# A change to a kernel

A Trainium2 kernel in raw Bass. Each change is traced through the code before it is run; then its result is given, and at the end why.

## The inputs

From the reference program:

~~~python
kernel_name = 'mk_adaln_d2_jaxref_r8_d7e0b1'
~~~

The reference program's inputs, by name, type and shape:

~~~text
L0_attn_x: float32 [1, 2048, 128]
L0_attn_W_q: float32 [128, 128]
L0_attn_W_dkv: float32 [128, 32]
L0_attn_W_uk: float32 [32, 128]
L0_attn_W_uv: float32 [32, 128]
L0_attn_W_o: float32 [128, 128]
L0_attn_ln_gamma: float32 [32]
L0_attn_ln_beta: float32 [32]
L0_ffn_Wr: float32 [8, 128]
L0_ffn_W1: float32 [8, 128, 512]
L0_ffn_W2: float32 [8, 512, 128]
L0_c: float32 [1, 128]
L0_wmod: float32 [128, 768]
L1_attn_Wq: float32 [16, 8, 8]
L1_attn_Wk: float32 [16, 8, 8]
L1_attn_Wv: float32 [16, 8, 8]
L1_attn_Wo: float32 [128, 128]
L1_ffn_gate_w: float32 [8, 128]
L1_ffn_expert_gate: float32 [8, 352, 128]
L1_ffn_expert_up: float32 [8, 352, 128]
L1_ffn_expert_down: float32 [8, 128, 352]
L1_ffn_shared_gate: float32 [352, 128]
L1_ffn_shared_up: float32 [352, 128]
L1_ffn_shared_down: float32 [128, 352]
L1_c: float32 [1, 128]
L1_wmod: float32 [128, 768]
~~~

## The kernel

This version passes the check below. Parts that the changes do not touch are left out, as marked.

~~~python
import numpy as np
import concourse.bass as bass
from concourse import mybir
# ... lines 4 to 9 stand in the diff
I32 = mybir.dt.int32
ACT = mybir.ActivationFunctionType
AX = mybir.AxisListType
P = 128
T = 2048
D = 128
H, HD = 16, 8
TILES = T // P
CH = 512
NC4 = T // CH
TPC = CH // P
LAT = 32
E8 = 8
FF0, FF1 = 512, 352
EPS = 1e-5
NEG = -1e30
SCALE = float(1 / np.sqrt(np.float32(HD)))
# ... lines 27 to 29 left out
MXBUF = 3
RTILES1 = 2 * T // P + E8 - 1
SLOTS = RTILES1 + 1
ROWS1 = SLOTS * P
F16 = mybir.dt.float16
C_ID, C_MN, C_MT, C_UP, C_BD, C_I8, C_IT, C_TH, C_IL, C_TK, C_TR, C_W = 0, 128, 256, 384, 512, 640, 648, 688, 704, 832, 864, 904
# ... lines 36 to 61 left out
def max_order():
    tiles = [m for g, Q in UNITS for m in max_tiles(g, Q)]
    at = [i for i, m in enumerate(tiles) if paired(m)]
# ... lines 65 to 77 left out
def schedule():
    base = max_order()
# ... lines 80 to 83 left out
    back = .13
    ready = [1e9] * NU
    free = [0.0] * MXBUF
# ... lines 87 to 168 left out
ORDER, ROT, _ = schedule()
# ... lines 170 to 180 left out
        self.sem, self.value = sem, 0
# ... lines 182 to 184 left out
def open_first(nc, m, dram):
    with ExitStack() as ctx:
        sb = lambda n, s, d=F32: ctx.enter_context(nc.sbuf_tensor(n, s, d))
        free_q, free_k = (t[1][:].bitcast(F32).rearrange("p j t -> p (j t)") for t in (m.QS, m.KS))
        xn, hT = free_q[:, 0:T].rearrange("p (b d) -> p b d", d=D), free_q[:, T:2 * T]
# ... lines 190 to 197 left out
        ln = LayerNorm(nc, ctx, m, 0, xn)
        parts, bank = m.parts, m.bank
# ... lines 200 to 204 left out
        silu_done, bc_done, cols_ready, rows_ready, rows_out = (m.sem(n) for n in ("silu_done", "bc_done", "cols_ready", "rows_ready", "rows_out"))
        gates, modc_ready, weights_ready = Count(m.sem("gates_chain")), Count(m.sem("modc_ready")), m.sem("weights_ready")
# ... lines 207 to 222 left out
        with nc.Block() as block:
# ... lines 224 to 252 left out
            def _(pe):
                def turn(c):
                    if c >= 2:
                        pe.wait_ge(ht_ready, c - 1)
                    ln.wait_chunk(pe, c)
                    for t4 in range(TPC):
                        mm = pe.transpose(bank[1 + c % 2][:, t4 * P:(t4 + 1) * P], xn[:, c * TPC + t4], m.consts[:, C_ID:C_ID + P])
                    mm.then_inc(turned, 1)
# ... lines 261 to 325 left out
            def _(act):
# ... lines 327 to 339 left out
                def split(n):
                    hi(n)
                    if n:
                        mid(n - 1)
# ... lines 344 to 363 left out
                for c in range(NC4):
                    act.wait_ge(latT_turned, c + 1)
                    act.activation(latT[:, cols(c)], bank[1 + c % 2][0:LAT], ACT.Identity, bias=m.lngb[:, 1:2],
                                   scale=m.lngb[:, 0:1]).then_inc(latT_ready, 1)
# ... lines 368 to 466 left out
            def _(g):
                for z, rows in enumerate((m.KS[0], m.QS[0])):
                    g.memset(rows[64:P].bitcast(F32), 0.).then_inc(pool_set, 1)
                    g.wait_ge(pool_set, z + 1)
                g.memset(m.VS[0][:], 0.).then_inc(pool_set, 1)
                g.wait_ge(pool_set, 3)
                g.memset(m.VS[0][:, :, :, HD:HD + 1], 1.).then_inc(pool_set, 1)
                g.wait_ge(pool_set, 4)
                for n in range(NS + 1):
                    if n < NS and n % 2:
                        add_turned(g, n)
                    if n:
                        i, c = steps[n - 1]
                        g.wait_ge(mid_done, n)
                        g.tensor_tensor(parts[i][:, 2, cols(c)], res[(n - 1) % 2][:], parts[i][:, 1, cols(c)], ALU.subtract).then_inc(lo_done, 1)
# ... lines 482 to 493 left out
class LayerNorm:
    def __init__(self, nc, ctx, m, n, xn):
        self.xn, self.taken = xn, 0
        self.roots = (0, NC4, NC4 + 1, 2 * NC4 + 1)[n]
        sb = lambda name, s: ctx.enter_context(nc.sbuf_tensor(f"{name}_ln{n}", s, F32))
        self.m, self.base = m, n * NC4
# ... lines 500 to 525 left out
    def normalise_on_act(self, act, c):
        act.wait_ge(self.shift_ready, self.shifts + c + 1)
        for b in range(c * TPC, (c + 1) * TPC):
            act.activation(self.xn[:, b], self.m.x[:, b], ACT.Identity, bias=self.shift[:, b:b + 1],
                           scale=self.y[:, b:b + 1]).then_inc(self.xn_ready, 1)
# ... lines 531 to 536 left out
def open_second(nc, m, dram):
    with ExitStack() as ctx:
        sb = lambda name, s, d=F32: ctx.enter_context(nc.sbuf_tensor(f"{name}_pj1", s, d))
        hT, xn, got = sb("hT", [P, T]), sb("xn", [P, TILES, D]), m.back
        res = [sb(f"res{i}", [P, CH]) for i in range(2)]
        ln = LayerNorm(nc, ctx, m, 2, xn)
        parts, bank = m.parts, m.bank
# ... lines 544 to 546 left out
        turned, ht_ready, v_ready, v_out, proj_ready, hi_done, r_done, mid_done, lo_done = (m.sem("pj1_" + k) for k in names)
        product = lambda n: bank[4 + n % 4]
        cols = lambda c: slice(c * CH, (c + 1) * CH)
        with nc.Block() as block:
            @block.sync
            def _(sp):
                clear_shift(sp, m, dram, 0, m.sem("first_in0"))
                for c in range(2):
                    for i in range(2):
                        sp.wait_ge(lo_done, 2 * c + i + 1)
                        store(sp, m, 1, dram, i, cols(c), m.sem(f"stored{c}"))
                    if c == 0:
                        sp.wait_ge(m.sem("stored0"), 16 * 3)
                        load_q(sp, m, 1, dram, 0, cols(0), m.sem("first_in0"))
                        load_k(sp, m, 1, dram, 0, cols(0), m.sem("first_in0"))
                for i in range(2):
                    sp.wait_ge(lo_done, NS - 1 + i)
                    store(sp, m, 1, dram, i, slice(T // 2, T), m.sem("stored2"))
            @block.tensor
            def _(pe):
                def turn(c):
                    ln.wait_chunk(pe, c)
                    if c >= 2:
                        pe.wait_ge(ht_ready, c - 1)
                    for t4 in range(TPC):
                        mm = pe.transpose(bank[c % 2][:, t4 * P:(t4 + 1) * P], xn[:, c * TPC + t4], m.consts[:, C_ID:C_ID + P])
                    mm.then_inc(turned, 1)
# ... lines 574 to 652 left out
            def _(g):
                for n, (i, c) in enumerate(steps):
                    g.wait_ge(mid_done, n + 1)
                    g.tensor_tensor(parts[i][:, 2, cols(c)], res[n % 2][:], parts[i][:, 1, cols(c)], ALU.subtract).then_inc(lo_done, 1)
# ... lines 657 to 680 left out
def load_group(eng, m, L, dram, g, done, before, under_way=2):
# ... lines 682 to 684 left out
    for a in range(3):
        rows = slice(3 * a * HD, 3 * (a + 1) * HD)
# ... lines 687 to 696 left out
def load_rows(sp, m, L, dram, got):
    for c in range(NC4):
        sp.dma_start(got[:, c * TPC:(c + 1) * TPC].rearrange("p b i d -> p b (i d)"),
                     dram[f"eo{L}"][0:2 * T].rearrange("(b p i) d -> p b (i d)", p=P, i=2)[:, c * TPC:(c + 1) * TPC]).then_inc(m.sem(f"rows_back{c}"), 16)
# ... lines 701 to 707 left out
def attention(nc, m, L, dram, weight_loads, ln):
    with ExitStack() as ctx:
        sb = lambda name, s, d=F32: ctx.enter_context(nc.sbuf_tensor(f"{name}_at{L}", s, d))
        QS, KS = m.QS, m.KS
# ... lines 712 to 744 left out
        with nc.Block() as block:
# ... lines 746 to 910 left out
            def _(act):
# ... lines 912 to 928 left out
                for item in ORDER:
                    if item[0] == "rot" and ROT[item[1]][0] == "diff":
                        rectify(item[1])
                    elif item[0] == "scores":
# ... lines 933 to 937 left out
                        act.activation(probs[:, s % 2, 2 * half:2 * half + 2, off:CH], st[half][:, :, off:CH], ACT.Exp,
                                       scale=SCALE).then_inc(exp_done[half], 1)
# ... lines 940 to 943 left out
            def _(v):
                if L == 0:
                    v.sem_inc(mx_free, MXBUF)
                for k, (kind, x) in enumerate(ROT):
# ... lines 948 to 951 left out
                    if kind == "max":
# ... lines 953 to 965 left out
                        if (j, qb, c) == (GH - 1, TPC - 1, Q):
                            v.wait_ge(mx_free, freed(k))
                            v.tensor_reduce(mx[:, u % 4, :], mxp[:, u % 4, :, Q >= 2:Q + 1], AX.X, ALU.max, negate=True).then_inc(max_final, 1)
# ... lines 969 to 981 left out
                    elif kind == "out":
                        xs = m.x[:, x * TPC:(x + 1) * TPC].rearrange("p b d -> p (b d)")
                        v.tensor_tensor(xs, xs, buf[:], ALU.add).then_inc(mx_free, 1)
                        v.wait_ge(mx_free, freed(k))
                        ln.stats(v, x)
                    else:
                        g, Q = UNITS[x]
                        sums = buf[:].rearrange("p (q j c) -> p q j c", j=GH, c=32)
                        v.reciprocal(rec[:, x % 2], sums[:, :, :, HD]).then_inc(rec_ready, 1)
# ... lines 991 to 997 stand in the diff
        S3 = [P, TILES, E8]
        val, eq, cand, sel2, both = (sb(k, S3) for k in "val eq cand sel2 both".split())
        m1, m2, ix, sm, dif, ex = (sb(k, [P, TILES]) for k in "m1 m2 ix sm dif ex".split())
        ohs, ranked = (m.back[:, 12 + 2 * i:14 + 2 * i].rearrange("p b i d -> p (b i d)")[:, 0:2 * TILES * E8].rearrange(
# ... lines 1002 to 1005 left out
        free = m.back[:].rearrange("p b i d -> p (b i d)")
        n32 = TILES * SLOTS
        is_hi, told = (free[:, i * n32:(i + 1) * n32].bitcast(F16).rearrange("p (t s) -> p t s", s=SLOTS) for i in range(2))
# ... lines 1009 to 1014 left out
        xn = m.rows[:, :, 0:D]
        ln.xn = xn
        rows_ready, split_ready, told_ready, lo_ready, found_ready = (m.sem("rt_" + n) for n in "rows split told lo found".split())
        grid = sb("grid", [P, 40, E8])
        turned, ht_ready, logits_ready, counted = (m.sem("rt_" + n) for n in "turned ht logits counted".split())
        both_ready, exp_in, exp_out, token_ready = (m.sem("rt_" + n) for n in "both exp_in exp_out token".split())
        k = m.rt_chain
        s4 = L * NC4
        C = m.consts
# ... lines 1024 to 1029 stand in the diff
                sp.wait_ge(rows_ready, L + 1)
                for c in range(NC4):
# ... lines 1032 to 1037 stand in the diff
                    ln.wait_chunk(pe, c)
                    for t4 in range(TPC):
                        mm = pe.transpose(m.bank[c][:, t4 * P:(t4 + 1) * P], xn[:, c * TPC + t4], C[:, C_ID:C_ID + P])
                    mm.then_inc(turned, 1)
                turn(0)
                for c in range(NC4):
                    if c + 1 < NC4:
                        turn(c + 1)
                    pe.wait_ge(ht_ready, s4 + c + 1)
                    for b in range(c * TPC, (c + 1) * TPC):
                        mm = pe.matmul(m.bank[4][:, b * E8:(b + 1) * E8], hT[:, b * P:(b + 1) * P], m.wr[L], start=True, stop=True)
# ... lines 1049 to 1054 left out
                if shared:
                    shared.second_products(pe)
                pe.wait_ge(told_ready, L + 1)
                for t in range(2 * TILES):
                    if t % 8 == 0:
                        pe.wait_ge(lo_ready, L * 4 + t // 8 + 1)
                    i = t // TILES
                    mm = pe.matmul(m.bank[4][:, 2 * P + i * SLOTS:2 * P + (i + 1) * SLOTS], is_lo[:, t], told[:, t],
                                   start=t % TILES == 0, stop=t % TILES == TILES - 1, skip_group_check=True)
# ... lines 1064 to 1069 stand in the diff
                for c in range(NC4):
                    act.wait_ge(turned, s4 + c + 1)
                    act.activation(hT[:, c * CH:(c + 1) * CH], m.bank[c][:], ACT.Identity, bias=m.modc[:, 4 * L + 2:4 * L + 3],
                                   scale=m.modc[:, 4 * L + 3:4 * L + 4]).then_inc(ht_ready, 1)
                act.wait_ge(exp_in, L + 1)
                if L == 0:
                    act.activation(ex[:], dif[:], ACT.Exp).then_inc(exp_out, 1)
                else:
# ... lines 1078 to 1083 stand in the diff
                for c in range(NC4):
                    ln.normalise(v, c)
                v.memset(ones[:], 1.).then_inc(both_ready, 1)
                v.memset(zero8[:], 0.).then_inc(k.sem, 1)
                v.tensor_copy(m.iota[:], C[:, C_IL:C_IL + P]).then_inc(k.sem, 1)
# ... lines 1089 to 1091 left out
                if L == 1:
                    v.tensor_reduce(m1[:], val[:], AX.X, ALU.max).then_inc(k.sem, 1)
# ... lines 1094 to 1096 left out
                    v.tensor_reduce(sm[:], val[:], AX.X, ALU.add).then_inc(k.sem, 1)
# ... lines 1098 to 1100 left out
                    v.tensor_tensor(val[:], val[:], bc(sm[:]), ALU.mult).then_inc(k.sem, 1)
                    v.wait_ge(k.sem, k.next())
                for src, top, oh in ((val, m1, oh1), (sel2, m2, oh2)):
                    v.tensor_reduce(top[:], src[:], AX.X, ALU.max).then_inc(k.sem, 1)
# ... lines 1105 to 1107 left out
                    v.tensor_tensor(cand[:], eq[:], iota, ALU.mult).then_inc(k.sem, 1)
                    v.wait_ge(k.sem, k.next())
                    v.tensor_reduce(ix[:], cand[:], AX.X, ALU.min).then_inc(k.sem, 1)
# ... lines 1111 to 1113 left out
                    if src is val:
                        v.scalar_tensor_tensor(f2(sel2[:]), f2(oh1), NEG, f2(val[:]), ALU.mult, ALU.add).then_inc(k.sem, 1)
# ... lines 1116 to 1176 left out
                v.tensor_reduce(slot[:], ranked.rearrange("p i b e -> p (i b) e"), AX.X, ALU.add).then_inc(k.sem, 1)
# ... lines 1178 to 1190 left out
                v.tensor_tensor(told, is_hi, C[:, C_TK:C_TK + 2 * TILES].unsqueeze(2).to_broadcast(S32), ALU.mult).then_inc(told_ready, 1)
# ... lines 1192 to 1198 left out
                v.tensor_tensor(filled[:], found[:, 0], found[:, 1], ALU.add).then_inc(k.sem, 1)
                v.tensor_scalar(m.second[:], found[:, 1], 0., None, ALU.is_gt).then_inc(k.sem, 1)
                wait_own(2)
                v.tensor_scalar(m.token[:], filled[:], -1., 0., ALU.add, ALU.max).then_inc(token_ready, 1)
                v.tensor_scalar(empty[:], filled[:], 0., None, ALU.is_equal).then_inc(k.sem, 1)
                v.scalar_tensor_tensor(row[:], filled[:], 2., m.second[:], ALU.mult, ALU.add).then_inc(k.sem, 1)
                wait_own(2)
                v.tensor_tensor(empty[:], empty[:], C[:, C_TR:C_TR + SLOTS], ALU.mult).then_inc(k.sem, 1)
                wait_own()
# ... lines 1208 to 1213 stand in the diff
                    shared.on_pool(g)
                g.wait_ge(m.sem("rt_stored"), 16 * NC4 * (L + 1))
# ... lines 1216 to 1221 stand in the diff
                         in_offset=bass.IndirectOffsetOnAxis(ap=m.token[:, n:n + 1], axis=0)).then_inc(m.sem(f"f{L}_taken{e}"), 16)
def put(g, m, L, dram, n, rows, done):
    g.indirect_dma_start(out=dram[f"eo{L}"], out_offset=bass.IndirectOffsetOnAxis(ap=m.dest[:, n:n + 1], axis=0),
                         in_=rows, in_offset=None).then_inc(done, 16)
class SharedExpert:
    ON_POOL = 9
    def __init__(self, m, gw, uw, dw):
        self.m, self.gw, self.uw, self.dw = m, gw, uw, dw
        free = [q[:].bitcast(F32).rearrange("p j t -> p (j t)") for q in m.QS]
        self.hid = [free[0][:, 3 * i * CH:3 * (i + 1) * CH].rearrange("p (f t) -> p f t", f=3) for i in range(2)]
        self.sg = [free[0][:, (6 + i) * CH:(7 + i) * CH] for i in range(2)]
        self.up = [free[1][:, i * CH:(i + 1) * CH] for i in range(2)]
        (self.gu_ready, self.silu_done, self.up_out, self.pool_hid, self.dve_hid, self.down_ready, self.x_done, self.folded) = (
            m.sem("sh_" + n) for n in "gu silu up_out pool_hid dve_hid down x folded".split())
# ... lines 1236 to 1240 left out
    def gate_up(self, pe, n):
        m, S = self.m, E8
        c, f = divmod(n, 3)
        o, w = BLOCKS1[f]
        if n - 2 >= self.ON_POOL:
            self.wait_hidden(pe, n - 2)
        elif n >= 2:
            pe.wait_ge(self.up_out, n - 1)
        for z, wt in enumerate((self.gw, self.uw)):
            mm = pe.matmul(m.bank[2 * (n % 2) + z][0:w], wt[:, S, o:o + w], m.hT[:, c * CH:(c + 1) * CH], start=True, stop=True)
        mm.then_inc(self.gu_ready, 1)
    def down(self, pe, c):
        m, S = self.m, E8
        if c == 0:
            pe.wait_ge(self.folded, 1)
        if c >= 2:
            pe.wait_ge(self.x_done, c - 1)
        self.wait_hidden(pe, 3 * c + 2)
        for t4 in range(TPC):
            for f, (o, w) in enumerate(BLOCKS1):
                mm = pe.matmul(m.bank[7 - c % 2][:, t4 * P:(t4 + 1) * P], self.hid[c % 2][0:w, f, t4 * P:(t4 + 1) * P],
                               self.dw[0:w, S, f], start=f == 0, stop=f == 2)
        mm.then_inc(self.down_ready, 1)
# ... lines 1264 to 1280 left out
    def on_act(self, act):
        for n in range(3 * NC4):
            w = BLOCKS1[n % 3][1]
            if n >= 2:
                self.wait_hidden(act, n - 2)
            act.wait_ge(self.gu_ready, n + 1)
            act.activation(self.sg[n % 2][0:w], self.m.bank[2 * (n % 2)][0:w], ACT.Silu).then_inc(self.silu_done, 1)
            if n < self.ON_POOL:
                act.copy(self.up[n % 2][0:w], self.m.bank[2 * (n % 2) + 1][0:w]).then_inc(self.up_out, 1)
    def on_pool(self, g):
        down = self.dw[:, E8]
        g.tensor_tensor(down, down, self.m.gates[:, 3:4, :].to_broadcast([P, 3, D]), ALU.mult).then_inc(self.folded, 1)
        for n in range(self.ON_POOL):
            c, f = divmod(n, 3)
            w = BLOCKS1[f][1]
            if c >= 2 and f == 0:
                g.wait_ge(self.down_ready, c - 1)
            g.wait_ge(self.silu_done, n + 1)
            g.wait_ge(self.up_out, n + 1)
            g.tensor_tensor(self.hid[c % 2][0:w, f], self.up[n % 2][0:w], self.sg[n % 2][0:w], ALU.mult).then_inc(self.pool_hid, 1)
    def add(self, v, c):
        v.wait_ge(self.down_ready, c + 1)
        xs = self.m.x[:, c * TPC:(c + 1) * TPC].rearrange("p b d -> p (b d)")
        v.tensor_tensor(xs, xs, self.m.bank[7 - c % 2][:], ALU.add).then_inc(self.x_done, 1)
        v.wait_ge(self.x_done, c + 1)
    def on_vector(self, v):
        def hidden(n):
            c, f = divmod(n, 3)
            w = BLOCKS1[f][1]
            if f == 0:
                v.wait_ge(self.down_ready, c - 1)
            v.wait_ge(self.silu_done, n + 1)
            v.tensor_tensor(self.hid[c % 2][0:w, f], self.m.bank[2 * (n % 2) + 1][0:w], self.sg[n % 2][0:w], ALU.mult).then_inc(self.dve_hid, 1)
        self.add(v, 0)
        self.add(v, 1)
        hidden(9)
        self.add(v, 2)
# ... lines 1318 to 1546 stand in the diff
        added, written = m.sem("cb_added"), m.sem("cb_written")
        with nc.Block() as block:
            @block.vector
            def _(v):
                for c in range(NC4):
                    add_rows(v, m, 1, c, got)
            @block.sync
            def _(sp):
                for c in range(NC4):
                    sp.wait_ge(added, (NC4 + c + 1) * 2)
                    sp.dma_start(out[0].rearrange("(b p) d -> p b d", p=P)[:, c * TPC:(c + 1) * TPC], m.x[:, c * TPC:(c + 1) * TPC]).then_inc(written, 16)
                sp.wait_ge(written, 16 * NC4)
class Memory:
    def __init__(self, nc, ctx):
        sb = lambda n, s, d=F32: ctx.enter_context(nc.sbuf_tensor(n, s, d))
        self.sems = {}
        self.new_sem = lambda n: ctx.enter_context(nc.semaphore(n))
        self.x, self.vall = sb("x", [P, TILES, D]), sb("vall", [P, TILES, D])
        self.QS = [sb(f"qs{p}", [P, GH, T], BF) for p in range(2)]
        self.KS = [sb(f"ks{p}", [P, GH, T], BF) for p in range(2)]
        self.VS = [sb(f"vs{p}", [P, TILES, GH, 32]) for p in range(2)]
        self.weights = sb("weights", [P, max(2 * E8 * FF0, (E8 + 1) * (2 * FF1 + 3 * D))])
        self.parts = [self.weights[:, 3 * i * T // 2:3 * (i + 1) * T // 2].bitcast(BF).rearrange("p (a t) -> p a t", a=3) for i in range(2)]
        self.pack, self.lpack = sb("pack_sb", [P, W_PACK]), sb("lpack_sb", [LAT, 2 * D + 2])
        at = {}
# ... lines 1572 to 1574 left out
        self.consts, self.wq, self.wdkv = at["consts"], at["wq0"], at["wdkv"]
# ... lines 1576 to 1580 left out
        self.modc, self.gates = sb("modc", [P, 8]), sb("gates", [P, 4, D])
        self.iota = sb("iota", [P, P], F16)
        self.token, self.dest, self.second = sb("token", [P, SLOTS], U32), sb("dest", [P, SLOTS], U32), sb("second", [P, SLOTS])
        self.tile_expert = sb("tile_expert", [P, 40], I32)
# ... lines 1585 to 1587 left out
        self.bank = [self.st[0][:, 0], self.st[0][:, 1], self.st[1][:, 0], self.st[1][:, 1]] + [b[:] for b in self.mxb] + [self.avb[:]]
# ... lines 1589 to 1591 left out
    def sem(self, name):
        if name not in self.sems:
            self.sems[name] = self.new_sem(name)
        return self.sems[name]
def adaln_two_layers(nc, *aps):
    dram = dict(zip(INPUTS, aps))
    out = aps[-1]
    for L in range(2):
# ... lines 1600 to 1603 left out
        dram[f"eo{L}"] = nc.dram_tensor(f"eo{L}", [2 * T + (0, ROWS1)[L], D], F32).ap()
    with ExitStack() as ctx:
        m = Memory(nc, ctx)
        open_first(nc, m, dram)
        for L in range(2):
# ... lines 1609 to 1612 left out
            with ExitStack() as wctx:
                if L == 0:
                    w1 = m.weights[:, 0:E8 * FF0].rearrange("p (e f) -> p e f", f=FF0)
                    w2 = m.weights[:, E8 * FF0:2 * E8 * FF0].rearrange("p (k d) -> p k d", d=D)
                    weight_loads = [(w1[:, e], dram["w1"][e]) for e in range(E8)] + [
                        (w2[:, 4 * e:4 * e + 4], dram["w2"][e].rearrange("(k p) d -> p k d", p=P)) for e in range(E8)]
                else:
                    n1 = (E8 + 1) * FF1
                    gw, uw = (m.weights[:, i * n1:(i + 1) * n1].rearrange("p (e f) -> p e f", f=FF1) for i in range(2))
                    dw = m.weights[:, 2 * n1:2 * n1 + (E8 + 1) * 3 * D].rearrange("p (e k d) -> p e k d", k=3, d=D)
                    weight_loads = [(dst[:, 3 * z:3 * z + 3], dram[key][:, 3 * z:3 * z + 3])
                                    for z in range(3) for dst, key in ((gw, "gw"), (uw, "uw"), (dw, "dw"))]
                m.weights_total += len(weight_loads)
                ln = LayerNorm(nc, lctx, m, 2 * L + 1, None)
                attention(nc, m, L, dram, weight_loads, ln)
                m.back = lctx.enter_context(nc.sbuf_tensor(f"back{L}", [P, TILES, 2, D], F32))
                m.hT = wctx.enter_context(nc.sbuf_tensor(f"hT{L}", [P, T], F32))
# ... lines 1630 to 1640 stand in the diff
    a = {k: np.asarray(v) for k, v in i.items()}
    q = np.arange(P)
    consts = np.zeros((P, C_W), np.float32)
    consts[:, C_ID:C_ID + P] = np.eye(P)
    consts[:, C_MN:C_MN + P] = np.where(q[None, :] <= q[:, None], 0, NEG)
    consts[:, C_MT:C_MT + P] = np.where(q[:, None] <= q[None, :], 0, NEG)
    consts[:, C_UP:C_UP + P] = q[:, None] < q[None, :]
    consts[:, C_BD:C_BD + P] = q[:, None] // HD == q[None, :] // HD
    consts[:, C_I8:C_I8 + E8] = np.arange(E8) - E8
    consts[:, C_IT:C_IT + 40] = np.arange(40)
    consts[:, C_TH:C_TH + TILES] = P * np.arange(TILES)
    consts[:, C_IL:C_IL + P] = np.arange(P)
    consts[:, C_TK:C_TK + 2 * TILES] = np.tile(P * np.arange(TILES), 2)[None, :] + q[:, None] + 1
# ... lines 1654 to 1660 left out
    dw = np.zeros((E8 + 1, 3 * P, D), np.float32)
# ... lines 1662 to 1691 left out
~~~

## The check

Each version is built for the chip and then run in the instruction-level simulator with its race detector on. The run must end, and the outputs must be finite and agree with the reference within bounds. A version can fail by a data race, a semaphore race, a deadlock, NaN or inf, wrong values, a read of memory that it has not written, or a refusal by the build. The simulator fills memory that was never written with NaN and refuses most reads of bytes that still belong to an earlier tile.

## Change 1, to the kernel above

~~~diff
--- before.py
+++ after.py
@@ -4,6 +4,7 @@
 from concourse.alu_op_type import AluOpType as ALU
 from contextlib import ExitStack
 from itertools import accumulate
+from collections import namedtuple
 F32 = mybir.dt.float32
 BF = mybir.dt.bfloat16
 U32 = mybir.dt.uint32
@@ -991,7 +992,7 @@
                         v.wait_ge(rec_ready, UB + x + 1)
                         v.tensor_tensor(att[:, TPC * Q:TPC * Q + TPC, GH * g:GH * g + GH], sums[:, :, :, 0:HD],
                                         rec[:, x % 2].unsqueeze(3).to_broadcast([P, TPC, GH, HD]), ALU.mult).then_inc(mx_free, 1)
-def route(nc, m, L, dram, ln, shared=None):
+def route(nc, m, L, dram, ln, experts, shared=None):
     with ExitStack() as ctx:
         sb = lambda name, s, d=F32: ctx.enter_context(nc.sbuf_tensor(f"{name}_rt{L}", s, d))
         hT = m.hT
@@ -1024,6 +1025,7 @@
         iota = C[:, C_I8:C_I8 + E8].unsqueeze(1).to_broadcast(S3)
         bc = lambda a: a.unsqueeze(2).to_broadcast(S3)
         f2 = lambda a: a.rearrange("p b e -> p (b e)")
+        later = experts(ctx)
         with nc.Block() as block:
             @block.sync
             def _(sp):
@@ -1032,6 +1034,7 @@
                     ln.wait_chunk(sp, c)
                     sp.dma_start(dram[f"table{L}"].rearrange("(b p) d -> p b d", p=P)[:, c * TPC:(c + 1) * TPC],
                                  m.rows[:, c * TPC:(c + 1) * TPC]).then_inc(m.sem("rt_stored"), 16)
+                later.on_sync(sp)
             @block.tensor
             def _(pe):
                 def turn(c):
@@ -1064,6 +1067,7 @@
                 mm.then_inc(found_ready, 1)
                 if shared:
                     shared.last_products(pe)
+                later.on_tensor(pe)
             @block.scalar
             def _(act):
                 ln.take_root(act)
@@ -1078,6 +1082,7 @@
                     act.activation(f2(val[:]), f2(val[:]), ACT.Exp).then_inc(exp_out, 1)
                 if shared:
                     shared.on_act(act)
+                later.on_act(act)
             @block.vector
             def _(v):
                 ln.invert(v)
@@ -1208,6 +1213,7 @@
                 v.scalar_tensor_tensor(m.dest[:], row[:], -2., empty[:], ALU.add, ALU.add).then_inc(m.sem("rt_dest"), 1)
                 if shared:
                     shared.on_vector(v)
+                later.on_vector(v)
             @block.gpsimd
             def _(g):
                 if shared:
@@ -1216,6 +1222,7 @@
                 g.wait_ge(token_ready, L + 1)
                 for n in range(TPC):
                     take(g, m, L, dram, n)
+                later.on_pool(g)
 def take(g, m, L, dram, n):
     e, t4 = (n % 4, 0) if L else (n // TPC, n % TPC)
     g.indirect_dma_start(out=m.got[e][:, t4], out_offset=None, in_=dram[f"table{L}"],
@@ -1318,229 +1325,223 @@
         hidden(10)
         hidden(11)
         self.add(v, 3)
-def experts0(nc, m, dram, w1, w2):
-    with ExitStack() as ctx:
-        sb = lambda name, s, d=F32: ctx.enter_context(nc.sbuf_tensor(f"{name}_f0", s, d))
-        rows, weight = m.got, [sb(f"weight{i}", [P, TPC]) for i in range(2)]
-        hT = [sb(f"hTf{i}", [P, CH]) for i in range(2)]
-        hid = [m.back[:, 8 * i:8 * (i + 1)].rearrange("p b i d -> p (b i d)").rearrange("p (f c) -> p f c", c=CH) for i in range(2)]
-        eo = [m.vall[:, 4 * i:4 * i + 4] for i in range(4)] + [m.hT[:].rearrange("p (b d) -> p b d", d=D)[:, 4 * i:4 * i + 4] for i in range(4)]
-        taken, weighted, stored = [m.sem(f"f0_taken{i}") for i in range(E8)], m.sem("f0_weighted"), m.sem("f0_stored")
-        turned, ht_ready, up_ready, hid_ready, down_ready, eo_ready = (m.sem("f0_" + n) for n in "turned ht up hid down eo".split())
-        FB = FF0 // P
-        bank = m.bank
-        with nc.Block() as block:
-            @block.gpsimd
-            def _(g):
-                for n in range(TPC, E8 * TPC):
-                    take(g, m, 0, dram, n)
-                g.wait_ge(m.sem("rt_dest"), 1)
-                for e in range(E8):
-                    for t4 in range(TPC):
-                        g.wait_ge(eo_ready, e * TPC + t4 + 1)
-                        put(g, m, 0, dram, e * TPC + t4, eo[e][:, t4], stored)
-                g.wait_ge(stored, 16 * TPC * E8)
-            @block.sync
-            def _(sp):
-                sp.wait_ge(stored, 16 * TPC * E8)
-                load_rows(sp, m, 0, dram, m.back)
-            @block.tensor
-            def _(pe):
-                def turn(e):
-                    pe.wait_ge(taken[e], 16 * TPC)
-                    for t4 in range(TPC):
-                        mm = pe.transpose(bank[e % 2][:, t4 * P:(t4 + 1) * P], rows[e][:, t4, 0:D], m.consts[:, C_ID:C_ID + P])
-                    mm.then_inc(turned, 1)
-                turn(0)
-                for e in range(E8):
-                    pe.wait_ge(ht_ready, e + 1)
-                    for f in range(FB):
-                        if e:
-                            pe.wait_ge(hid_ready, (e - 1) * FB + f + 1)
-                        pe.matmul(bank[2 + f][:], w1[:, e, f * P:(f + 1) * P], hT[e % 2][:], start=True, stop=True).then_inc(up_ready, 1)
-                    if e + 1 < E8:
-                        turn(e + 1)
-                    if e >= 2:
-                        pe.wait_ge(eo_ready, (e - 1) * TPC)
-                    for t4 in range(TPC):
-                        for f in range(FB):
-                            if t4 == 0:
-                                pe.wait_ge(hid_ready, e * FB + f + 1)
-                            mm = pe.matmul(bank[6 + e % 2][:, t4 * P:(t4 + 1) * P], hid[e % 2][:, f, t4 * P:(t4 + 1) * P], w2[:, e * FB + f],
-                                           start=f == 0, stop=f == FB - 1)
-                    mm.then_inc(down_ready, 1)
-            @block.scalar
-            def _(act):
-                def modulate(e):
-                    act.wait_ge(turned, e + 1)
-                    act.activation(hT[e % 2][:], bank[e % 2][:], ACT.Identity, bias=m.modc[:, 2:3], scale=m.modc[:, 3:4]).then_inc(ht_ready, 1)
-                modulate(0)
-                for e in range(E8):
-                    for f in range(FB):
-                        if e >= 2 and f == 0:
-                            act.wait_ge(down_ready, e - 1)
-                        act.wait_ge(up_ready, e * FB + f + 1)
-                        act.activation(hid[e % 2][:, f], bank[2 + f][:], ACT.Gelu).then_inc(hid_ready, 1)
-                    if e + 1 < E8:
-                        modulate(e + 1)
-            @block.vector
-            def _(v):
-                def weigh(e):
-                    v.wait_ge(taken[e], 16 * TPC)
-                    w = weight[e % 2][:]
-                    if e >= 2:
-                        v.wait_ge(eo_ready, (e - 1) * TPC)
-                    v.tensor_tensor(w, rows[e][:, :, D + 1], m.second[:, e * TPC:(e + 1) * TPC], ALU.mult).then_inc(weighted, 1)
-                    v.wait_ge(weighted, 2 * e + 1)
-                    v.tensor_tensor(w, w, rows[e][:, :, D], ALU.add).then_inc(weighted, 1)
-                weigh(0)
-                for e in range(E8):
-                    if e + 1 < E8:
-                        weigh(e + 1)
-                    v.wait_ge(weighted, 2 * e + 2)
-                    v.wait_ge(down_ready, e + 1)
-                    for t4 in range(TPC):
-                        v.scalar_tensor_tensor(eo[e][:, t4], bank[6 + e % 2][:, t4 * P:(t4 + 1) * P], weight[e % 2][:, t4:t4 + 1],
-                                               m.gates[:, 1], ALU.mult, ALU.mult).then_inc(eo_ready, 1)
+Engines = namedtuple("Engines", "on_sync on_tensor on_act on_vector on_pool")
+def experts0(nc, m, dram, ctx, w1, w2):
+    sb = lambda name, s, d=F32: ctx.enter_context(nc.sbuf_tensor(f"{name}_f0", s, d))
+    rows, weight = m.got, [sb(f"weight{i}", [P, TPC]) for i in range(2)]
+    hT = [m.weights[:, 2 * E8 * FF0 + i * CH:2 * E8 * FF0 + (i + 1) * CH] for i in range(2)]
+    hid = [m.back[:, 8 * i:8 * (i + 1)].rearrange("p b i d -> p (b i d)").rearrange("p (f c) -> p f c", c=CH) for i in range(2)]
+    eo = [m.vall[:, 4 * i:4 * i + 4] for i in range(4)] + [m.hT[:].rearrange("p (b d) -> p b d", d=D)[:, 4 * i:4 * i + 4] for i in range(4)]
+    taken, weighted, stored = [m.sem(f"f0_taken{i}") for i in range(E8)], m.sem("f0_weighted"), m.sem("f0_stored")
+    turned, ht_ready, up_ready, hid_ready, down_ready, eo_ready = (m.sem("f0_" + n) for n in "turned ht up hid down eo".split())
+    FB = FF0 // P
+    bank = m.bank
+    def on_pool(g):
+        for n in range(TPC, E8 * TPC):
+            take(g, m, 0, dram, n)
+        g.wait_ge(m.sem("rt_dest"), 1)
+        for e in range(E8):
+            for t4 in range(TPC):
+                g.wait_ge(eo_ready, e * TPC + t4 + 1)
+                put(g, m, 0, dram, e * TPC + t4, eo[e][:, t4], stored)
+        g.wait_ge(stored, 16 * TPC * E8)
+    def on_sync(sp):
+        sp.wait_ge(stored, 16 * TPC * E8)
+        load_rows(sp, m, 0, dram, m.back)
+    def on_tensor(pe):
+        def turn(e):
+            pe.wait_ge(taken[e], 16 * TPC)
+            for t4 in range(TPC):
+                mm = pe.transpose(bank[e % 2][:, t4 * P:(t4 + 1) * P], rows[e][:, t4, 0:D], m.consts[:, C_ID:C_ID + P])
+            mm.then_inc(turned, 1)
+        turn(0)
+        for e in range(E8):
+            pe.wait_ge(ht_ready, e + 1)
+            for f in range(FB):
+                if e:
+                    pe.wait_ge(hid_ready, (e - 1) * FB + f + 1)
+                pe.matmul(bank[2 + f][:], w1[:, e, f * P:(f + 1) * P], hT[e % 2][:], start=True, stop=True).then_inc(up_ready, 1)
+            if e + 1 < E8:
+                turn(e + 1)
+            if e >= 2:
+                pe.wait_ge(eo_ready, (e - 1) * TPC)
+            for t4 in range(TPC):
+                for f in range(FB):
+                    if t4 == 0:
+                        pe.wait_ge(hid_ready, e * FB + f + 1)
+                    mm = pe.matmul(bank[6 + e % 2][:, t4 * P:(t4 + 1) * P], hid[e % 2][:, f, t4 * P:(t4 + 1) * P], w2[:, e * FB + f],
+                                   start=f == 0, stop=f == FB - 1)
+            mm.then_inc(down_ready, 1)
+    def on_act(act):
+        def modulate(e):
+            act.wait_ge(turned, e + 1)
+            act.activation(hT[e % 2][:], bank[e % 2][:], ACT.Identity, bias=m.modc[:, 2:3], scale=m.modc[:, 3:4]).then_inc(ht_ready, 1)
+        modulate(0)
+        for e in range(E8):
+            for f in range(FB):
+                if e >= 2 and f == 0:
+                    act.wait_ge(down_ready, e - 1)
+                act.wait_ge(up_ready, e * FB + f + 1)
+                act.activation(hid[e % 2][:, f], bank[2 + f][:], ACT.Gelu).then_inc(hid_ready, 1)
+            if e + 1 < E8:
+                modulate(e + 1)
+    def on_vector(v):
+        def weigh(e):
+            v.wait_ge(taken[e], 16 * TPC)
+            w = weight[e % 2][:]
+            if e >= 2:
+                v.wait_ge(eo_ready, (e - 1) * TPC)
+            v.tensor_tensor(w, rows[e][:, :, D + 1], m.second[:, e * TPC:(e + 1) * TPC], ALU.mult).then_inc(weighted, 1)
+            v.wait_ge(weighted, 2 * e + 1)
+            v.tensor_tensor(w, w, rows[e][:, :, D], ALU.add).then_inc(weighted, 1)
+        weigh(0)
+        for e in range(E8):
+            if e + 1 < E8:
+                weigh(e + 1)
+            v.wait_ge(weighted, 2 * e + 2)
+            v.wait_ge(down_ready, e + 1)
+            for t4 in range(TPC):
+                v.scalar_tensor_tensor(eo[e][:, t4], bank[6 + e % 2][:, t4 * P:(t4 + 1) * P], weight[e % 2][:, t4:t4 + 1],
+                                       m.gates[:, 1], ALU.mult, ALU.mult).then_inc(eo_ready, 1)
+    return Engines(on_sync, on_tensor, on_act, on_vector, on_pool)
 BLOCKS1 = [(0, P), (P, P), (2 * P, FF1 - 2 * P)]
-def experts1(nc, m, dram, gw, uw, dw):
-    with ExitStack() as ctx:
-        sb = lambda name, s, d=F32: ctx.enter_context(nc.sbuf_tensor(f"{name}_f1", s, d))
-        rows, weight = [r[:, 0] for r in m.got], [sb(f"weight{i}", [P, 1]) for i in range(4)]
-        weighted = m.sem("f1_weighted")
-        hT = [sb(f"hTt{i}", [P, P]) for i in range(2)]
-        sg = [sb(f"sg{i}", [P, FF1]) for i in range(2)]
-        hid = [sb(f"hid{i}", [P, FF1]) for i in range(2)]
-        hidT = [sb(f"hidT{i}", [P, 3, P]) for i in range(2)]
-        eo = [sb(f"eo{i}", [P, D]) for i in range(4)]
-        taken, stored = [m.sem(f"f1_taken{i}") for i in range(4)], [m.sem(f"f1_stored{i}") for i in range(4)]
-        (turned, ht_ready, gu_ready, silu_done, hid_ready, hid_turned, hidT_ready, down_ready, eo_ready) = (
-            m.sem("f1_" + n) for n in "turned ht gu silu hid hid_turned hidT down eo".split())
-        G, U, X, O = m.bank[0:2], m.bank[2:4], m.bank[4:6], m.bank[6:8]
-        N, ident = RTILES1, m.consts[:, C_ID:C_ID + P]
-        Q4 = ROWS1 // P // 4
-        with nc.Block() as block:
-            @block.gpsimd
-            def _(g):
-                g.wait_ge(m.sem("rt_dest"), 2)
-                for n in range(4, N + 7):
-                    if n < N:
-                        g.wait_ge(turned, n - 3)
-                        g.wait_ge(weighted, n - 3)
-                        take(g, m, 1, dram, n)
-                    if n >= 7:
-                        g.wait_ge(eo_ready, n - 6)
-                        put(g, m, 1, dram, n - 7, eo[(n - 7) % 4][:], stored[(n - 7) % 4])
-                for z in range(4):
-                    g.wait_ge(stored[z], 16 * len(range(z, N, 4)))
-            @block.sync
-            def _(sp):
-                for z in range(4):
-                    sp.wait_ge(stored[z], 16 * len(range(z, N, 4)))
-                load_rows(sp, m, 1, dram, m.back)
-            @block.tensor
-            def _(pe):
-                expert = lambda n: pe.value_load(m.tile_expert[0:1, bass.ds(n, 1)], min_val=0, max_val=E8 - 1)
-                def turn(z, q):
-                    pe.wait_ge(taken[z], 16 * (q + 1))
-                    pe.transpose(X[z % 2][:, 0:P], rows[z][:, 0:D], ident).then_inc(turned, 1)
-                def gate_up(n, z):
-                    e = expert(n)
-                    pe.wait_ge(ht_ready, n + 1)
-                    pe.matmul(G[z % 2][:, 0:FF1], hT[z % 2][:], gw[:, bass.ds(e, 1), :], start=True, stop=True)
-                    pe.matmul(U[z % 2][:, 0:FF1], hT[z % 2][:], uw[:, bass.ds(e, 1), :], start=True, stop=True).then_inc(gu_ready, 1)
-                def turn_hidden(n, z, later=True):
-                    if later:
-                        pe.wait_ge(ht_ready, n + 3)
-                    pe.wait_ge(hid_ready, n + 1)
-                    for f, (o, w) in enumerate(BLOCKS1):
-                        mm = pe.transpose(X[z % 2][0:w, (f + 1) * P:(f + 2) * P], hid[z % 2][:, o:o + w], ident)
-                    mm.then_inc(hid_turned, 1)
-                def down(n, z, reused=True):
-                    e = expert(n)
-                    if reused:
-                        pe.wait_ge(eo_ready, n - 1)
-                    pe.wait_ge(hidT_ready, n + 1)
-                    for f, (o, w) in enumerate(BLOCKS1):
-                        mm = pe.matmul(O[z % 2][:, 0:P], hidT[z % 2][0:w, f], dw[0:w, bass.ds(e, 1), f], start=f == 0, stop=f == 2)
-                    mm.then_inc(down_ready, 1)
-                turn(0, 0)
-                turn(1, 0)
-                gate_up(0, 0)
-                for n in range(1, 5):
-                    turn((n + 1) % 4, (n + 1) // 4)
-                    gate_up(n, n % 4)
-                    turn_hidden(n - 1, (n - 1) % 4)
-                    if n >= 2:
-                        down(n - 2, (n - 2) % 4, n >= 4)
-                with pe.Fori(1, Q4 - 1) as i:
-                    for z in range(1, 5):
-                        turn((z + 1) % 4, i + (z + 1) // 4)
-                        gate_up(4 * i + z, z % 4)
-                        turn_hidden(4 * i + z - 1, (z - 1) % 4)
-                        down(4 * i + z - 2, (z - 2) % 4)
-                for n in range(4 * Q4 - 3, N):
-                    if n + 1 < N:
-                        turn((n + 1) % 4, (n + 1) // 4)
-                    gate_up(n, n % 4)
-                    turn_hidden(n - 1, (n - 1) % 4, n + 1 < N)
-                    down(n - 2, (n - 2) % 4)
-                turn_hidden(N - 1, (N - 1) % 4, False)
-                down(N - 2, (N - 2) % 4)
-                down(N - 1, (N - 1) % 4)
-            @block.scalar
-            def _(act):
-                def modulate(n, z):
-                    act.wait_ge(turned, n + 1)
-                    act.activation(hT[z % 2][:], X[z % 2][:, 0:P], ACT.Identity, bias=m.modc[:, 6:7], scale=m.modc[:, 7:8]).then_inc(ht_ready, 1)
-                def silu(n, z, reused=True):
-                    if reused:
-                        act.wait_ge(hid_ready, n - 1)
-                    act.wait_ge(gu_ready, n + 1)
-                    act.activation(sg[z % 2][:], G[z % 2][:, 0:FF1], ACT.Silu).then_inc(silu_done, 1)
-                modulate(0, 0)
-                for n in range(4):
-                    modulate(n + 1, n + 1)
-                    silu(n, n, n >= 2)
-                with act.Fori(1, Q4 - 1) as i:
-                    for z in range(4):
-                        modulate(4 * i + z + 1, z + 1)
-                        silu(4 * i + z, z)
-                for n in range(4 * Q4 - 4, N):
-                    if n + 1 < N:
-                        modulate(n + 1, n + 1)
-                    silu(n, n)
-            @block.vector
-            def _(v):
-                def weigh(n):
-                    z = n % 4
-                    if n >= 4:
-                        v.wait_ge(eo_ready, n - 3)
-                    v.wait_ge(taken[z], 16 * (n // 4 + 1))
-                    v.scalar_tensor_tensor(weight[z][:], rows[z][:, D + 1:D + 2], m.second[:, n:n + 1], rows[z][:, D:D + 1],
-                                           ALU.mult, ALU.add).then_inc(weighted, 1)
-                def hidden(n):
-                    v.wait_ge(silu_done, n + 1)
-                    v.tensor_tensor(hid[n % 2][:], U[n % 2][:, 0:FF1], sg[n % 2][:], ALU.mult).then_inc(hid_ready, 1)
-                def hidden_turned(n):
-                    v.wait_ge(hid_turned, n + 1)
-                    v.tensor_copy(hidT[n % 2][:], X[n % 2][:, P:4 * P].rearrange("p (f t) -> p f t", t=P)).then_inc(hidT_ready, 1)
-                def finish(n):
-                    if n >= 4:
-                        v.wait_ge(stored[n % 4], 16 * (n // 4))
-                    v.wait_ge(down_ready, n + 1)
-                    v.wait_ge(weighted, n + 1)
-                    v.scalar_tensor_tensor(eo[n % 4][:], O[n % 2][:, 0:P], weight[n % 4][:], m.gates[:, 3], ALU.mult, ALU.mult).then_inc(eo_ready, 1)
-                weigh(0)
-                for n in range(N + 2):
-                    if n + 1 < N:
-                        weigh(n + 1)
-                    if n < N:
-                        hidden(n)
-                    if 1 <= n <= N:
-                        hidden_turned(n - 1)
-                    if n >= 2:
-                        finish(n - 2)
+def experts1(nc, m, dram, ctx, gw, uw, dw):
+    sb = lambda name, s, d=F32: ctx.enter_context(nc.sbuf_tensor(f"{name}_f1", s, d))
+    rows, weight = [r[:, 0] for r in m.got], [sb(f"weight{i}", [P, 1]) for i in range(4)]
+    weighted = m.sem("f1_weighted")
+    free, at = m.QS[1][:].bitcast(F32).rearrange("p j t -> p (j t)"), 2 * CH
+    def part(w):
+        nonlocal at
+        at += w
+        return free[:, at - w:at]
+    hT = [part(P) for i in range(2)]
+    sg = [part(FF1) for i in range(2)]
+    hid = [part(FF1) for i in range(2)]
+    hidT = [part(3 * P).rearrange("p (f t) -> p f t", t=P) for i in range(2)]
+    eo = [part(D) for i in range(4)]
+    taken, stored = [m.sem(f"f1_taken{i}") for i in range(4)], [m.sem(f"f1_stored{i}") for i in range(4)]
+    (turned, ht_ready, gu_ready, silu_done, hid_ready, hid_turned, hidT_ready, down_ready, eo_ready) = (
+        m.sem("f1_" + n) for n in "turned ht gu silu hid hid_turned hidT down eo".split())
+    G, U, X, O = m.bank[0:2], m.bank[2:4], m.bank[4:6], m.bank[6:8]
+    N, ident = RTILES1, m.consts[:, C_ID:C_ID + P]
+    Q4 = ROWS1 // P // 4
+    def on_pool(g):
+        g.wait_ge(m.sem("rt_dest"), 2)
+        for n in range(4, N + 7):
+            if n < N:
+                g.wait_ge(turned, n - 3)
+                g.wait_ge(weighted, n - 3)
+                take(g, m, 1, dram, n)
+            if n >= 7:
+                g.wait_ge(eo_ready, n - 6)
+                put(g, m, 1, dram, n - 7, eo[(n - 7) % 4][:], stored[(n - 7) % 4])
+        for z in range(4):
+            g.wait_ge(stored[z], 16 * len(range(z, N, 4)))
+    def on_sync(sp):
+        for z in range(4):
+            sp.wait_ge(stored[z], 16 * len(range(z, N, 4)))
+        load_rows(sp, m, 1, dram, m.back)
+    def on_tensor(pe):
+        expert = lambda n: pe.value_load(m.tile_expert[0:1, bass.ds(n, 1)], min_val=0, max_val=E8 - 1)
+        def turn(z, q):
+            pe.wait_ge(taken[z], 16 * (q + 1))
+            pe.transpose(X[z % 2][:, 0:P], rows[z][:, 0:D], ident).then_inc(turned, 1)
+        def gate_up(n, z):
+            e = expert(n)
+            pe.wait_ge(ht_ready, n + 1)
+            pe.matmul(G[z % 2][:, 0:FF1], hT[z % 2][:], gw[:, bass.ds(e, 1), :], start=True, stop=True)
+            pe.matmul(U[z % 2][:, 0:FF1], hT[z % 2][:], uw[:, bass.ds(e, 1), :], start=True, stop=True).then_inc(gu_ready, 1)
+        def turn_hidden(n, z, later=True):
+            if later:
+                pe.wait_ge(ht_ready, n + 3)
+            pe.wait_ge(hid_ready, n + 1)
+            for f, (o, w) in enumerate(BLOCKS1):
+                mm = pe.transpose(X[z % 2][0:w, (f + 1) * P:(f + 2) * P], hid[z % 2][:, o:o + w], ident)
+            mm.then_inc(hid_turned, 1)
+        def down(n, z, reused=True):
+            e = expert(n)
+            if reused:
+                pe.wait_ge(eo_ready, n - 1)
+            pe.wait_ge(hidT_ready, n + 1)
+            for f, (o, w) in enumerate(BLOCKS1):
+                mm = pe.matmul(O[z % 2][:, 0:P], hidT[z % 2][0:w, f], dw[0:w, bass.ds(e, 1), f], start=f == 0, stop=f == 2)
+            mm.then_inc(down_ready, 1)
+        turn(0, 0)
+        turn(1, 0)
+        gate_up(0, 0)
+        for n in range(1, 5):
+            turn((n + 1) % 4, (n + 1) // 4)
+            gate_up(n, n % 4)
+            turn_hidden(n - 1, (n - 1) % 4)
+            if n >= 2:
+                down(n - 2, (n - 2) % 4, n >= 4)
+        with pe.Fori(1, Q4 - 1) as i:
+            for z in range(1, 5):
+                turn((z + 1) % 4, i + (z + 1) // 4)
+                gate_up(4 * i + z, z % 4)
+                turn_hidden(4 * i + z - 1, (z - 1) % 4)
+                down(4 * i + z - 2, (z - 2) % 4)
+        for n in range(4 * Q4 - 3, N):
+            if n + 1 < N:
+                turn((n + 1) % 4, (n + 1) // 4)
+            gate_up(n, n % 4)
+            turn_hidden(n - 1, (n - 1) % 4, n + 1 < N)
+            down(n - 2, (n - 2) % 4)
+        turn_hidden(N - 1, (N - 1) % 4, False)
+        down(N - 2, (N - 2) % 4)
+        down(N - 1, (N - 1) % 4)
+    def on_act(act):
+        def modulate(n, z):
+            act.wait_ge(turned, n + 1)
+            act.activation(hT[z % 2][:], X[z % 2][:, 0:P], ACT.Identity, bias=m.modc[:, 6:7], scale=m.modc[:, 7:8]).then_inc(ht_ready, 1)
+        def silu(n, z, reused=True):
+            if reused:
+                act.wait_ge(hid_ready, n - 1)
+            act.wait_ge(gu_ready, n + 1)
+            act.activation(sg[z % 2][:], G[z % 2][:, 0:FF1], ACT.Silu).then_inc(silu_done, 1)
+        modulate(0, 0)
+        for n in range(4):
+            modulate(n + 1, n + 1)
+            silu(n, n, n >= 2)
+        with act.Fori(1, Q4 - 1) as i:
+            for z in range(4):
+                modulate(4 * i + z + 1, z + 1)
+                silu(4 * i + z, z)
+        for n in range(4 * Q4 - 4, N):
+            if n + 1 < N:
+                modulate(n + 1, n + 1)
+            silu(n, n)
+    def on_vector(v):
+        def weigh(n):
+            z = n % 4
+            if n >= 4:
+                v.wait_ge(eo_ready, n - 3)
+            v.wait_ge(taken[z], 16 * (n // 4 + 1))
+            v.scalar_tensor_tensor(weight[z][:], rows[z][:, D + 1:D + 2], m.second[:, n:n + 1], rows[z][:, D:D + 1],
+                                   ALU.mult, ALU.add).then_inc(weighted, 1)
+        def hidden(n):
+            v.wait_ge(silu_done, n + 1)
+            v.tensor_tensor(hid[n % 2][:], U[n % 2][:, 0:FF1], sg[n % 2][:], ALU.mult).then_inc(hid_ready, 1)
+        def hidden_turned(n):
+            v.wait_ge(hid_turned, n + 1)
+            v.tensor_copy(hidT[n % 2][:], X[n % 2][:, P:4 * P].rearrange("p (f t) -> p f t", t=P)).then_inc(hidT_ready, 1)
+        def finish(n):
+            if n >= 4:
+                v.wait_ge(stored[n % 4], 16 * (n // 4))
+            v.wait_ge(down_ready, n + 1)
+            v.wait_ge(weighted, n + 1)
+            v.scalar_tensor_tensor(eo[n % 4][:], O[n % 2][:, 0:P], weight[n % 4][:], m.gates[:, 3], ALU.mult, ALU.mult).then_inc(eo_ready, 1)
+        weigh(0)
+        for n in range(N + 2):
+            if n + 1 < N:
+                weigh(n + 1)
+            if n < N:
+                hidden(n)
+            if 1 <= n <= N:
+                hidden_turned(n - 1)
+            if n >= 2:
+                finish(n - 2)
+    return Engines(on_sync, on_tensor, on_act, on_vector, on_pool)
 def combine(nc, m, dram, out):
     with ExitStack() as ctx:
         got = m.back
@@ -1630,11 +1631,9 @@
                 m.rows = wctx.enter_context(nc.sbuf_tensor(f"rows{L}", [P, TILES, ROW], F32))
                 m.got = [wctx.enter_context(nc.sbuf_tensor(f"taken{L}_{z}", [P, TPC, ROW], F32)) for z in range((E8, 4)[L])]
                 if L == 0:
-                    route(nc, m, L, dram, ln)
-                    experts0(nc, m, dram, w1, w2)
+                    route(nc, m, L, dram, ln, lambda at: experts0(nc, m, dram, at, w1, w2))
                 else:
-                    route(nc, m, L, dram, ln, SharedExpert(m, gw, uw, dw))
-                    experts1(nc, m, dram, gw, uw, dw)
+                    route(nc, m, L, dram, ln, lambda at: experts1(nc, m, dram, at, gw, uw, dw), SharedExpert(m, gw, uw, dw))
         combine(nc, m, dram, out)
 INPUTS = ["x", "mod", "pack", "lpack", "cos", "sin", "zo", "zrow", "w1", "w2", "gw", "uw", "dw"]
 def layout(i):
~~~

### Trace

**1. The hunks, in order.**
- Import of `namedtuple`.
- `route` gains `experts`. `later = experts(ctx)` is called after the route's own `sb` allocations and before its `nc.Block()`.
- `later.on_sync`, `on_tensor`, `on_act`, `on_vector` and `on_pool` are appended to the five engine bodies. The experts' own blocks disappear, and with them the boundary between route and experts.
- `experts0`: `hT` moves to `m.weights[:, 8192:9216]`; `weight` stays `sb`, now under the route's stack.
- `experts1`: `hT, sg, hid, hidT, eo` become slices of `m.QS[1]` viewed as F32, from column 1024. Only `weight` stays `sb`.
- The caller passes lambdas.

**2. Build questions.** `part` declares `nonlocal at`, and `at` is a local of `experts1`, so it binds. `Engines` and `take` are module names defined before any call. The semaphores come from `m.sem`, which uses the outer stack. The new live `sb` growth beside the route is 2·16 bytes (L=0) or 4·4 bytes (L=1) of payload per partition. The SBUF total cannot be formed, but the large buffers were moved out of the allocator, so growth is small.

**3. Do the new slices fit?**
- `weights` holds max(8192, 9·(704+384)=9792) floats. `w1` and `w2` end at 2·8·512 = 8192. The two `hT` cover 8192..9216, inside 9792. `parts` ends at 6144.
- `QS[1]`: `open_first` slices its F32 view to 2T = 4096. The parts start at 1024: `hT` 256 → 1280, `sg` 704 → 1984, `hid` 704 → 2688, `hidT` 768 → 3456, `eo` 512 → 3968. The shared expert's `up` occupies 0..1024 of that view; `hid` and `sg` of the shared expert lie in `QS[0]`. All of these are disjoint.

**4. Is each moved buffer written before it is read?** `hT` is filled whole by `modulate`, `sg` by `silu`, `hid` by `hidden`, `hidT` by a full `tensor_copy`, and `eo` by `finish`. `hidT` for f=2 copies rows 96..127 of X that the 96-wide transpose does not write, but the matmul uses `hidT[z % 2][0:w, f]`, and the PSUM source is unchanged by this diff. Nothing new is read unwritten.

**5. L=0, what gates the first expert work?** PE `turn(0)` waits for `taken[0]` ≥ 64. The four takes follow `g.wait_ge(token_ready, 1)`. `token_ready` comes from the `m.token` instruction, which stands after `wait_own(2)`, covering `filled` and `m.second`, the printed readers of `found`. Thus a chain runs vector → pool → DMA → PE.

**6. L=0 banks.**
- `turn(0)` writes bank 0. ACT read banks 0..3 in the route with `ht_ready` increments, and PE waited on `pe.wait_ge(ht_ready, s4 + c + 1)` for c=0..3. Closed.
- The first up matmuls write banks 2..5. Bank 4 held logits and `found` (columns 256..336). `filled` and `m.second`, the printed readers of `found`, finished before the token, by step 5; the reads of the bank itself are left out.
- Banks 6 and 7 have no printed use in the L=0 route. Any unseen vector read in the left-out middle lies ahead of the token instruction in that in-order queue; its exact waits are left out.

**7. L=0 SBUF overlap: `hid` lives in `m.back`, where the route keeps `ohs`, `ranked`, `is_hi` and `told`.** `told` is at floats 640..1280, inside `hid[0]` (0..2048). PE reads `told` in the found matmuls. ACT's first Gelu waits `up_ready` ≥ 1, given by a PE matmul behind them; the Trainium skill's TensorE page says matmuls start and complete in program order. The vector's reads of `ranked` precede `told_ready`. After the token only `filled`, `empty`, `row`, `m.second` and `m.dest` remain in use. Where `filled`, `empty` and `row` are allocated is left out; no printed line puts them in `m.back`.

**8. L=0 remaining.** `eo[4..7]` lie over `m.hT`. Vector writes `eo[4]` after `down_ready` ≥ 5, while PE's logit reads of `m.hT` came earlier on PE. `m.dest` is read by `put` after `rt_dest` ≥ 1. `m.second` is read by `weigh(0)` on vector after `wait_own(2)`. `load_rows` into `m.back` waits for `stored` ≥ 16·32 = 512, which needs every `eo`, hence every down matmul that reads `hid`.

**9. L=1: can the routed experts overwrite banks the shared expert still uses?**
- `turn(0,0)` and `turn(1,0)` write banks 4 and 5; `found` was read before the token, as above.
- `gate_up(0,0)` writes banks 0 and 2 after `ht_ready` ≥ 1. ACT's `modulate(0,0)` stands after all of `shared.on_act`, whose last Silus read bank 0 (n=10) and bank 2 (n=11). ScalarE's queue is strict FIFO in the Trainium skill's PSUM page, so these reads are behind it.
- `gate_up(1)` writes banks 1 and 3. Vector's `hidden(10)` reads bank 1 and `hidden(11)` bank 3. `down(pe, 3)` has `self.wait_hidden(pe, 3 * c + 2)`, n=11, and `last_products` precedes `later.on_tensor`. The helper's body and which `down` calls sit in `last_products` are left out; `add(v, 3)` does require the fourth `down`.
- `down(0)` writes bank 6. `add(v, 3)` reads bank 7-1 = 6 and waits for `x_done` ≥ 4 on vector. `hidden_turned(0)` comes later on vector, and PE waits `hidT_ready` ≥ 1. The same wait orders bank 7 (`add(v, 2)`).

**10. `m.tile_expert`: is PE's `value_load` ordered now that the boundary is gone?** `gate_up(0)` calls `expert(0)` before its `ht_ready` wait, but after `turn(1,0)`'s wait on `taken[1]` ≥ 16, which follows the token. The bodies of SP, ACT and Pool in the route are nearly all printed and show no writer. The writer is therefore most likely in the omitted vector lines, all before the token instruction. Its increment is not visible; if it joins the `k.sem` chain, the token orders it.

**11. Cyclic waits.** Shared parts depend only on shared or route semaphores. L=1 Pool: `shared.on_pool` → `token_ready` → takes 0..3 → `rt_dest` ≥ 2 → take 4, with `turned` ≥ 1 and `weighted` ≥ 1. `weigh(0)` needs `taken[0]` ≥ 16, already issued. Middle, n=20: `turned` ≥ 17 and `weighted` ≥ 17; `put` 13 with `eo_ready` ≥ 14. At the end, n=45: `put` 38 with `eo_ready` ≥ 39. `weigh(n)` for n=17 waits `eo_ready` ≥ 14, produced at vector trip 15, before trip 16 calls `weigh(17)`. No cycle appears.

**12. Semaphores.** The `f0_` and `f1_` names are per layer, and each wait on a full DMA multiple covers all increments issued to it: `taken[e]` totals 64 with a wait at 64; each `f1_taken` is reused only after `turned` and `weighted`. The merge adds no increments.

**13. Weighing.** No printed line fails. The riskiest access is PE's read of `m.tile_expert` and its writes of banks 0..7 without the block boundary; `g.wait_ge(token_ready, L + 1)`, through `taken`, and `wait_hidden` in `down` close the visible parts. The residual risk is a data race through the omitted allocations (`row`, `empty`) or the unseen `tile_expert` increment. The forecast is a pass.

Verdict before the run: it passes the check (chance of passing: 80 in 100).

### Result

The version passed the check. It also gave the right result on a Trainium2 chip.

## Why change 1 passed

A near version was refused by the build:

~~~text
AssertionError: ran out of SBUF while allocating tensor hTf0_f0 (dt.float32[128, 512]); need 2048B, have 1264B (base=228080, top=229344)
  line 1028, in route: later = experts(ctx)
  line 1629, in <lambda>: route(nc, m, L, dram, ln, lambda at: experts0(nc, m, dram, at, w1, w2))
  line 1332, in experts0: hT = [sb(f"hTf{i}", [P, CH]) for i in range(2)]
  line 1330, in <lambda>: sb = lambda name, s, d=F32: ctx.enter_context(nc.sbuf_tensor(f"{name}_f0", s, d))
~~~

From that version to this one:

~~~diff
--- before.py
+++ after.py
@@ -1330,5 +1330,5 @@
     sb = lambda name, s, d=F32: ctx.enter_context(nc.sbuf_tensor(f"{name}_f0", s, d))
     rows, weight = m.got, [sb(f"weight{i}", [P, TPC]) for i in range(2)]
-    hT = [sb(f"hTf{i}", [P, CH]) for i in range(2)]
+    hT = [m.weights[:, 2 * E8 * FF0 + i * CH:2 * E8 * FF0 + (i + 1) * CH] for i in range(2)]
     hid = [m.back[:, 8 * i:8 * (i + 1)].rearrange("p b i d -> p (b i d)").rearrange("p (f c) -> p f c", c=CH) for i in range(2)]
     eo = [m.vall[:, 4 * i:4 * i + 4] for i in range(4)] + [m.hT[:].rearrange("p (b d) -> p b d", d=D)[:, 4 * i:4 * i + 4] for i in range(4)]
@@ -1410,9 +1410,14 @@
     rows, weight = [r[:, 0] for r in m.got], [sb(f"weight{i}", [P, 1]) for i in range(4)]
     weighted = m.sem("f1_weighted")
-    hT = [sb(f"hTt{i}", [P, P]) for i in range(2)]
-    sg = [sb(f"sg{i}", [P, FF1]) for i in range(2)]
-    hid = [sb(f"hid{i}", [P, FF1]) for i in range(2)]
-    hidT = [sb(f"hidT{i}", [P, 3, P]) for i in range(2)]
-    eo = [sb(f"eo{i}", [P, D]) for i in range(4)]
+    free, at = m.QS[1][:].bitcast(F32).rearrange("p j t -> p (j t)"), 2 * CH
+    def part(w):
+        nonlocal at
+        at += w
+        return free[:, at - w:at]
+    hT = [part(P) for i in range(2)]
+    sg = [part(FF1) for i in range(2)]
+    hid = [part(FF1) for i in range(2)]
+    hidT = [part(3 * P).rearrange("p (f t) -> p f t", t=P) for i in range(2)]
+    eo = [part(D) for i in range(4)]
     taken, stored = [m.sem(f"f1_taken{i}") for i in range(4)], [m.sem(f"f1_stored{i}") for i in range(4)]
     (turned, ht_ready, gu_ready, silu_done, hid_ready, hid_turned, hidT_ready, down_ready, eo_ready) = (
~~~

The easiest place to break was SBUF space. `later = experts(ctx)` runs inside the route's `ExitStack`, so whatever the experts allocate lives beside the route's buffers; before, the experts had a stack of their own.

In the near version `hT` was `sb(f"hTf{i}", [P, CH])`, 512·4 = 2048 B each. The message says `need 2048B, have 1264B` (229344 − 228080), so the first of the two was already 784 B short.

The passing line is `hT = [m.weights[:, 2 * E8 * FF0 + i * CH:2 * E8 * FF0 + (i + 1) * CH] for i in range(2)]`. It allocates nothing: floats 8192..9216 lie in `weights`, which has max(8192, 9792) columns, and layer 0's `w1` and `w2` end at 8192. Only the `weight` tiles remain as new allocations.

In layer 1, `part` places 2944 floats (11776 B) in `QS[1]` at 1024..3968, beyond the shared expert's `up` at 0..1024. The near build stopped at layer 0, so whether layer 1 would also have run out is not run.

The deciding rule, that stacked allocations must fit under `top`, comes from the message. With the block boundary gone, order rests on semaphores such as `g.wait_ge(token_ready, L + 1)`; the near run, refused at build, shows nothing about those.

The trace in hindsight. The forecast was right. Steps 2 and 3 decided it: few new allocations, and slices that fit.

Step 7 is false in "only `filled`, `empty`, `row`, `m.second` and `m.dest` remain in use": the vector also reads `C[:, C_TR:C_TR + SLOTS]` after the token. That is constant data, so the conclusion stands.

Step 2 had only "growth is small", beside a total it could not form. The near message shows 1264 B left at that point, after the layer 0 `weight` tiles. Step 13 named `m.tile_expert` and the banks as riskiest, while the near run failed on space.

Steps 6, 7, 9 and 10 leaned on left-out lines. The pass settles in the simulator the doubts over `row`, `empty`, `tile_expert` and banks 6 and 7, and the chip gave the right result.

To carry over. When two phases' allocation stacks are merged so that their engine streams run in one block, check that the later phase's buffers fit beside the earlier one's. Where they are moved onto old storage, check the slice bounds and the last user of those bytes.
